# A change to a kernel

A Trainium2 kernel in Tile for eight cores. Each change is traced through the code before it is run; then its result is given, and at the end why.

## The inputs

From the reference program:

~~~python
kernel_name = 'mk_adj_resnorm_d2_adj_r2_4d058d'
~~~

The reference program's inputs, by name, type and shape, before any split over the cores:

~~~text
x: bfloat16 [3327, 256]
adj: bfloat16 [3327, 3327]
L0_gnn_Wks: bfloat16 [8, 256, 64]
L0_gnn_Wqs: bfloat16 [8, 256, 64]
L0_gnn_Wvs: bfloat16 [8, 256, 64]
L0_gnn_Wo: bfloat16 [8, 64, 256]
L1_gnn_W_sa: bfloat16 [256, 256]
L1_gnn_a_sa: bfloat16 [1, 512]
L1_gnn_W_gcnb: bfloat16 [256, 256]
L1_gnn_b_gcnb: bfloat16 [256]
L1_gnn_Wa: bfloat16 [1, 512]
L1_gnn_ba: bfloat16 [1]
L1_gnn_Wb: bfloat16 [1, 512]
L1_gnn_bb: bfloat16 [1]
~~~

## The kernel

This version passes the check below.

~~~python
import concourse.bass as bass
from concourse import mybir
F32 = mybir.dt.float32
BF = mybir.dt.bfloat16
ACTF = mybir.ActivationFunctionType
ALU = mybir.AluOpType
RG = [list(range(8))]
N = 3327
D = 256
Q = 416
NT = 26
EYE = 1.0078125
EB = 22
LO, HI = 1e-20, 1e30
FE = mybir.ALL_ENGINES
QB = [(0, 128), (128, 128), (256, 128), (384, 32)]
def input_shard_spec():
    return {}
def kernel(tc, ins, outs):
    nc = tc.nc
    x, adj, out = ins["x"], ins["adj"], outs[0]
    Wq, Wk, Wv, Wo = (ins["L0_gnn_W" + s] for s in ("qs", "ks", "vs", "o"))
    pool = tc.sbuf_pool(name="sb", bufs=1)
    psp = tc.psum_pool(name="ps", bufs=1)
    epool = tc.sbuf_pool(name="ep", bufs=1)
    with pool as sb, psp as ps, epool as ep:
        sched = tc.manual_schedule()
        sched.__enter__()
        pid = nc.sync.partition_id()
        pidv = nc.vector.partition_id()
        xq = sb.tile([128, 3, D], BF, name="xq")
        xq3 = sb.tile([32, D], BF, name="xq3")
        wq = sb.tile([128, 2, 8, 64], BF, name="wq")
        wk = sb.tile([128, 2, 8, 64], BF, name="wk")
        wv = sb.tile([128, 2, 8, 64], BF, name="wv")
        wo = sb.tile([128, 4, D + 8], BF, name="wo")
        xl = sb.tile([128, 2, D], BF, name="xl")
        arow = [(sb, ep)[k // 2].tile([104, 3328], BF, tag=("z", "u")[k // 2], bufs=2, name=f"arow{k}") for k in range(4)]
        arow3 = sb.tile([32, 3328], BF, tag="t3", name="arowl")
        blk = sb.tile([128, 3, 128], BF, name="blk")
        last = (pid * 2911 + 6) // 7 + 415
        def load_w(eng, w, src, h0, h1):
            for c in range(2):
                eng.dma_start(out=w[:, c, h0:h1], in_=src[h0:h1, c * 128:(c + 1) * 128, :].rearrange("h p k -> p h k"))
        for k in range(4):
            nc.vector.memset(arow[k][:, N:3328], 0.0)
        nc.vector.memset(arow3[:, N:3328], 0.0)
        load_w(nc.scalar, wk, Wk, 0, 2)
        load_w(nc.scalar, wv, Wv, 0, 2)
        nc.sync.dma_start(out=xq[:], in_=x[bass.ds(pid * Q, 384), :].rearrange("(b p) d -> p b d", p=128))
        nc.sync.dma_start(out=xq3[0:31, :], in_=x[bass.ds(pid * Q + 384, 31), :])
        nc.sync.dma_start(out=xq3[31:32, :], in_=x[bass.ds(last, 1), :])
        def load_adj(k):
            n = 103 if k == 3 else 104
            nc.sync.dma_start(out=arow[k][0:n, 0:N], in_=adj[bass.ds(pid * Q + 104 * k, n), :])
        load_adj(0)
        load_adj(1)
        ident = sb.tile([128, 128], BF, name="ident")
        eyec = sb.tile([128, 128], BF, name="eyec")
        ones = sb.tile([128, 128], BF, name="ones")
        identf = sb.tile([128, 128], F32, name="identf")
        epst = sb.tile([128, 1], F32, name="epst")
        s_all = sb.tile([128, 3, 4, 2], F32, name="s_all")
        nc.gpsimd.memset(ident[:], 0.0)
        nc.gpsimd.affine_select(out=ident[:], in_=ident[:], pattern=[[-1, 128]], compare_op=ALU.not_equal, fill=1.0, base=0, channel_multiplier=1)
        load_w(nc.gpsimd, wq, Wq, 0, 2)
        for r in range(8):
            n = 31 if r == 7 else 32
            nc.gpsimd.dma_start(out=xl[(r % 4) * 32:(r % 4) * 32 + n, r // 4, :], in_=x[Q * r + 384:Q * r + 384 + n, :])
        nc.gpsimd.dma_start(out=xl[127:128, 1, :], in_=x[N - 1:N, :])
        nc.vector.memset(ones[:], 1.0)
        nc.vector.memset(epst[:], 1e-5)
        nc.vector.memset(s_all[:], 1.0)
        mhalf = sb.tile([128, 1], F32, name="mhalf")
        nc.vector.memset(mhalf[:], -0.5)
        warm = sb.tile([128, 1], BF, name="warm")
        nc.scalar.activation(warm[:], epst[:], ACTF.Exp)
        nc.vector.tensor_scalar_mul(eyec[:], ident[:], EYE)
        nc.vector.tensor_copy(identf[:], ident[:])
        sel = sb.tile([128, 2], F32, name="sel")
        sel4 = sb.tile([128, 1], F32, name="sel4")
        for h in range(2):
            nc.vector.tensor_tensor(out=sel[:, h:h + 1], in0=identf[:, 32 * h:32 * h + 1], in1=identf[:, 64 + 32 * h:65 + 32 * h], op=ALU.add)
        nc.vector.tensor_tensor(out=sel4[:], in0=sel[:, 0:1], in1=sel[:, 1:2], op=ALU.add)
        def spsum(dt=F32, n=512, name="s"):
            return ps.tile([128, 2, n], dt, tag="s", bufs=3, name=name)
        flip = [0]
        def bank(dt=F32, name="bk"):
            flip[0] ^= 1
            return ps.tile([128, 512 if dt == F32 else 1024], dt, tag=("o", "sm")[flip[0]], bufs=1, name=name)
        def cp(eng, dst, src):
            (eng.copy if eng is nc.scalar else eng.tensor_copy)(dst, src)
        wps = bank(name="warmps")
        for i in range(34):
            nc.tensor.matmul(wps[:, 0:128], lhsT=ones[:], rhs=ones[:], start=True, stop=True)
        xqT = sb.tile([128, 2, Q], BF, name="xqT")
        xlT = sb.tile([128, 2, D], BF, name="xlT")
        for c in range(2):
            pt = spsum(BF, 1024)
            for b in range(3):
                nc.tensor.transpose(pt[:, 0, 128 * b:128 * b + 128], xq[:, b, 128 * c:128 * c + 128], ident[:])
            nc.tensor.transpose(pt[:, 0, 384:416], xq3[:, 128 * c:128 * c + 128], ident[0:32, 0:32])
            cp((nc.vector, nc.scalar)[c], xqT[:, c, :], pt[:, 0, 0:Q])
        qTs = sb.tile([128, 4, Q], BF, name="qT")
        qT = [qTs[:, p] for p in range(4)]
        kvs = [sb.tile([128, 768], BF, name=f"kvs{p}") for p in range(4)]
        kvs0 = kvs[0]
        kv = sb.tile([128, 4, 8, 768], BF, name="kv")
        kvg = [kv[:, p] for p in range(4)]
        kl = sb.tile([128, 4, D], BF, name="kl")
        vl = sb.tile([128, 4, D], BF, name="vl")
        def proj(dst, w, p, src, n, eng):
            t = bank()
            for c in range(2):
                nc.tensor.matmul(t[:, 0:n], lhsT=w[:, c, 2 * p:2 * p + 2, :].rearrange("p h k -> p (h k)"), rhs=src[:, c, 0:n], start=(c == 0), stop=(c == 1))
            cp(eng, dst, t[:, 0:n])
        proj(kvs0[:, 0:384], wk, 0, xqT, 384, nc.vector)
        t = bank()
        for b in range(3):
            for c in range(2):
                nc.tensor.matmul(t[:, 128 * b:128 * b + 128], lhsT=xqT[:, c, 128 * b:128 * b + 128], rhs=wv[:, c, 0:2].rearrange("p h k -> p (h k)"), start=(c == 0), stop=(c == 1))
        cp(nc.scalar, kvs0[:, 384:768], t[:, 0:384])
        cc_cm = tc.collective(replica_groups=RG, shared_outs=kvg, sems=5)
        cc = cc_cm.__enter__()
        incs = []
        def bc(i, dst, src, pat="R p f -> S p R f"):
            incs.append((i, cc.remote_dma_broadcast_einops(dst, src, remote_sem=cc.sems[i], repeat=pat), dst))
        bc(0, kvg[0][:, :, 0:384], kvs0[:, 0:384])
        bc(1, kvg[0][:, :, 384:768], kvs0[:, 384:768])
        nc.vector.tensor_copy(arow[2][0:1, 0:1], kvs0[0:1, 767:768])
        load_adj(2)
        load_adj(3)
        nc.sync.dma_start(out=arow[3][103:104, 0:N], in_=adj[bass.ds(last, 1), :])
        for w, src in ((wk, Wk), (wv, Wv), (wq, Wq)):
            load_w(nc.sync, w, src, 2, 8)
        nc.sync.dma_start(out=arow3[0:31, 0:N], in_=adj[bass.ds(pid * Q + 384, 31), :])
        nc.sync.dma_start(out=arow3[31:32, 0:N], in_=adj[bass.ds(last, 1), :])
        for b in range(3):
            nc.sync.dma_start(out=blk[:, b, :], in_=adj[bass.ds(pid * Q + 128 * b, 128), bass.ds(pid * Q + 128 * b, 128)])
        nc.sync.dma_start(out=wo[:, :, 0:D], in_=Wo[:, :, :].flatten().rearrange("(c p o) -> p c o", p=128, o=D))
        wsa = sb.tile([128, 2, D], BF, name="wsa")
        wgb = sb.tile([128, 2, 258], BF, name="wgb")
        asab = sb.tile([128, 2, D], BF, name="asab")
        w8 = sb.tile([128, 2, 8], BF, name="w8")
        w4, w4l = w8[:, :, 0:4], w8[:, :, 4:8]
        brow = sb.tile([1, 258], BF, name="brow")
        nc.sync.dma_start(out=wsa[:], in_=ins["L1_gnn_W_sa"][:, :].rearrange("(c p) o -> p c o", p=128))
        nc.sync.dma_start(out=wgb[:, :, 0:256], in_=ins["L1_gnn_W_gcnb"][:, :].rearrange("(c p) o -> p c o", p=128))
        with nc.allow_non_contiguous_dma(reason="small vectors"):
            for i, w in enumerate(("Wa", "Wb")):
                v = ins["L1_gnn_" + w][0, :].rearrange("(s c p) -> p s c", p=128, c=2)
                nc.sync.dma_start(out=wgb[:, :, 256 + i], in_=v[:, 0, :])
                nc.sync.dma_start(out=w4[:, :, 2 + i], in_=v[:, 1, :])
        nc.sync.dma_start(out=asab[:].rearrange("p a b -> p (a b)"), in_=ins["L1_gnn_a_sa"][0:1, :].to_broadcast([128, 512]))
        nc.sync.dma_start(out=brow[:, 0:256], in_=ins["L1_gnn_b_gcnb"][:].rearrange("(a b) -> a b", a=1))
        nc.sync.dma_start(out=brow[:, 256:257], in_=ins["L1_gnn_ba"][:].rearrange("(a b) -> a b", a=1))
        nc.sync.dma_start(out=brow[:, 257:258], in_=ins["L1_gnn_bb"][:].rearrange("(a b) -> a b", a=1))
        blk3 = sb.tile([32, 128], BF, name="blk3")
        svT = sb.tile([128, 4, 128], BF, name="svT")
        aT = sb.tile([128, NT, Q], BF, name="aT")
        al = sb.tile([104, 4, 2, 128], BF, name="al")
        def eye(k, eng):
            own = arow[k][:, bass.ds(pidv * Q + 104 * k, 104)]
            nc.vector.tensor_tensor(out=own, in0=own, in1=eyec[0:104, 0:104], op=ALU.max)
            eng.tensor_copy(al[:, k].rearrange("p j (r c) -> p (j r) c", c=32), arow[k][:].rearrange("p (r c) -> p r c", c=Q)[:, :, 384:416])
        def transpose_adj(k, engs, gs=(0, 1, 2)):
            for g in gs:
                pt = bank(BF, "pa")
                ts = list(range(9 * g, min(9 * g + 9, NT)))
                for i, t in enumerate(ts):
                    c0 = (t // 3) * Q + (t % 3) * 128
                    src = arow[k][:, c0:c0 + 128] if t < 24 else al[:, k, t - 24, :]
                    nc.tensor.transpose(pt[:, 104 * i:104 * i + 104], src, ident[0:104, 0:104])
                cp(engs[g], aT[:, ts[0]:ts[-1] + 1, 104 * k:104 * k + 104], pt[:, 0:104 * len(ts)].rearrange("p (a b) -> p a b", b=104))
        ats = sb.tile([128, 4, Q], BF, name="at")
        at = [ats[:, p] for p in range(4)]
        def kT(p, t):
            if t < 24:
                return kvg[p][:, t // 3, (t % 3) * 128:(t % 3) * 128 + 128]
            return kl[:, p, (t - 24) * 128:(t - 24) * 128 + 128]
        def vt(p, t):
            if t < 24:
                return kvg[p][:, t // 3, 384 + (t % 3) * 128:512 + (t % 3) * 128]
            return vl[:, p, (t - 24) * 128:(t - 24) * 128 + 128]
        acc = {}
        es = {}
        def qk(p, t):
            s = spsum(name="sc")
            for h in range(2):
                r = slice(64 * h, 64 * h + 64)
                nc.tensor.matmul(s[:, h, 0:Q], lhsT=kT(p, t)[r, :], rhs=qT[p][r, :], start=True, stop=True)
            e = es[p, t] = ep.tile([128, 2, Q], BF, tag="e", bufs=EB, name="e")
            nc.scalar.activation(e[:], s[:, :, 0:Q], ACTF.Exp, scale=0.125)
        def mask(p, t):
            e = es[p, t]
            nc.vector.tensor_tensor(out=e[:], in0=e[:], in1=aT[:, t:t + 1, :].to_broadcast([128, 2, Q]), op=ALU.mult)
        def av(p, t):
            if t == 0:
                acc[p] = (ps.tile([128, 512], F32, tag="o", bufs=1, name="o"), ps.tile([128, 512], F32, tag="sm", bufs=1, name="sm"))
            v = vt(p, t)
            for h in range(2):
                r = slice(64 * h, 64 * h + 64)
                nc.tensor.matmul(acc[p][0][r, 0:Q], lhsT=v[:, r], rhs=es[p, t][:, h, :], start=(t == 0), stop=(t == NT - 1))
            if t == NT - 1:
                oS = nrm[p] = [ep.tile([128, Q], F32, tag="oS", bufs=1, name="oS")]
                nc.vector.tensor_copy(oS[0][:], acc[p][0][:, 0:Q])
        def sums(p, t):
            for h in range(2):
                g = 32 * h + 64 * (t % 2)
                nc.tensor.matmul(acc[p][1][g:g + 32, 0:Q], lhsT=ones[:, 0:32], rhs=es[p, t][:, h, :], start=(t < 2), stop=(t >= NT - 2), tile_position=(0, g))
            if t == NT - 1:
                smS = ep.tile([128, Q], F32, tag="smS", bufs=1, name="smS")
                nrm[p].append(smS)
                if p < 3:
                    nc.vector.tensor_copy(smS[:], acc[p][1][:, 0:Q])
                else:
                    nc.scalar.copy(smS[:, 0:256], acc[p][1][:, 0:256])
                    nc.vector.tensor_copy(smS[:, 256:Q], acc[p][1][:, 256:Q])
        nrm = {}
        def norm_b(p):
            smS = nrm[p][1]
            st = spsum(name="st")[:, 0, 0:8]
            for b, (q0, n) in enumerate(QB):
                nc.tensor.matmul(st[0:n, 2 * b:2 * b + 2], lhsT=smS[:, q0:q0 + n], rhs=sel[:], start=True, stop=True)
            def post():
                sa = s_all[:, p].rearrange("p a b -> p (a b)")
                nc.vector.tensor_copy(sa[:, 0:6], st[:, 0:6])
                nc.vector.tensor_copy(sa[0:32, 6:8], st[0:32, 6:8])
                rr = ep.tile([128, 8], F32, tag="rr", bufs=2, name="rr")
                nc.vector.reciprocal(rr[:], sa)
                rp = ep.tile([128, 8, 64], F32, tag="rp", bufs=1, name="rp")
                nrm[p].append(rp)
                nc.vector.tensor_copy(rp[:], rr[:].unsqueeze(2).to_broadcast([128, 8, 64]))
            return post if p == 2 else post()
        def norm_c(p):
            oS, smS, rp = nrm[p]
            st = spsum(name="st")
            for b, (q0, n) in enumerate(QB):
                nc.tensor.transpose(st[:, 0, q0:q0 + n], rp[0:n, 2 * b:2 * b + 2, :].rearrange("p a b -> p (a b)"), identf[0:n, 0:n])
            def post():
                nc.vector.tensor_tensor(out=at[p], in0=oS[:], in1=st[:, 0, 0:Q], op=ALU.mult)
            return post if p == 2 else post()
        eye(0, nc.gpsimd)
        transpose_adj(0, (nc.scalar, nc.vector, nc.scalar))
        proj(qT[0], wq, 0, xqT, Q, nc.vector)
        eye(1, nc.gpsimd)
        transpose_adj(1, (nc.vector, nc.scalar, nc.vector))
        for i, inc, dst in incs:
            cc.wait_inc(cc.sems[i], inc, acquire=[dst])
        def xl_t():
            pt = bank(BF)
            for c in range(2):
                for j in range(2):
                    nc.tensor.transpose(pt[:, 256 * c + 128 * j:256 * c + 128 * j + 128], xl[:, j, 128 * c:128 * c + 128], ident[:])
            nc.vector.tensor_copy(xlT[:].rearrange("p a b -> p (a b)"), pt[:, 0:512])
        def mm(out, lhsT, rhs):
            for c in range(2):
                nc.tensor.matmul(out, lhsT=lhsT(c), rhs=rhs(c), start=(c == 0), stop=(c == 1))
        def w2(w, p):
            return lambda c: w[:, c, 2 * p:2 * p + 2, :].rearrange("p h k -> p (h k)")
        def kv_proj(p):
            t = spsum()
            mm(t[:, 0, 0:384], w2(wk, p), lambda c: xqT[:, c, 0:384])
            for b in range(3):
                mm(t[:, 1, 128 * b:128 * b + 128], lambda c: xqT[:, c, 128 * b:128 * b + 128], w2(wv, p))
            nc.vector.tensor_copy(kvs[p][:].rearrange("p (a b) -> p a b", b=384), t[:, :, 0:384])
        def ql_proj(p):
            t = spsum()
            if p:
                mm(t[:, 0, 0:Q], w2(wq, p), lambda c: xqT[:, c, :])
            mm(t[:, 1, 0:256], w2(wk, p), lambda c: xlT[:, c, :])
            for j in range(2):
                mm(t[:, 1, 256 + 128 * j:384 + 128 * j], lambda c: xlT[:, c, 128 * j:128 * j + 128], w2(wv, p))
            if p:
                nc.vector.tensor_copy(qT[p], t[:, 0, 0:Q])
            nc.vector.tensor_copy(kl[:, p, :], t[:, 1, 0:256])
            nc.vector.tensor_copy(vl[:, p, :], t[:, 1, 256:512])
        def eye_t(k, g):
            if g == 0:
                eye(k, nc.gpsimd)
            transpose_adj(k, (nc.vector,) * 3, (g,))
        def send(p):
            bc(p + 1, kvg[p], kvs[p][:])
            i, inc, dst = incs[-1]
            cc.wait_inc(cc.sems[i], inc, acquire=[dst])
        tiles = [(p, t) for p in range(4) for t in range(NT)]
        fill = {0: [xl_t], 2: [lambda: ql_proj(0)],
                7: [lambda: eye_t(2, 0)], 8: [lambda: eye_t(2, 1)], 9: [lambda: eye_t(2, 2)],
                10: [lambda: eye_t(3, 0), lambda: masks(3)], 11: [lambda: eye_t(3, 1), lambda: masks(6)], 12: [lambda: eye_t(3, 2), lambda: masks(9)],
                13: [lambda: masks(12)], 15: [lambda: kv_proj(1), lambda: send(1)], 17: [lambda: ql_proj(1)]}
        sfill = {4: [lambda: kv_proj(2), lambda: send(2)], 5: [lambda: ql_proj(2), lambda: small()], 6: [lambda: norm_b(0)], 7: [lambda: norm_c(0)],
                 8: [lambda: kv_proj(3), lambda: send(3), lambda: cc_cm.__exit__(None, None, None)], 9: [lambda: ql_proj(3)], 11: [lambda: norm_b(1)], 12: [lambda: norm_c(1), lambda: ex.update(woT=small_w())],
                 13: [lambda: small_t(), lambda: small_x(ex["woT"])], 15: [lambda: norm_b(2)], 16: [lambda: norm_c(2)]}
        srg = sb.tile([128, 8, 3], F32, name="srg")
        srd = nc.dram_tensor("srd", [256, 1], F32)
        x1d = nc.dram_tensor("x1d", [256, D], BF)
        ex = {}
        def open_x1():
            ex["x1g"] = [ep.tile([128, 8, D], BF, tag="u", bufs=2, name=f"x1g{b}") for b in range(2)] + [sb.tile([128, 8, D], BF, tag="t3", name="x1g2")]
            ex["cm"] = tc.collective(replica_groups=RG, shared_outs=[srg[:], *(g[:] for g in ex["x1g"]), srd[:, :], x1d[:, :]], sems=6)
            ex["cc"] = ex["cm"].__enter__()
        def bcx(i, dst, src, pat="R p f -> S p R f"):
            c = ex["cc"]
            inc = c.remote_dma_broadcast_einops(dst, src, remote_sem=c.sems[i], repeat=pat)
            c.wait_inc(c.sems[i], inc, acquire=[dst])
        masked = [0]
        def masks(hi):
            for i in range(masked[0], min(hi, len(tiles))):
                mask(*tiles[i])
            masked[0] = hi
        wlr = sb.tile([128, 2, 2], F32, name="wlr")
        junk = sb.tile([128, D], F32, name="junk")
        wlf = sb.tile([128, 2, 2], F32, name="wlf")
        wsum = sb.tile([128, 4], F32, name="wsum")
        wof = sb.tile([128, 4, 4], F32, name="wof")
        def small():
            a3 = arow3[:].rearrange("p (r c) -> p r c", c=Q)
            nc.vector.tensor_copy(blk3[:].rearrange("p (r c) -> p r c", c=32), a3[:, bass.ds(pidv // 4 * 4, 4), 384:416])
            g = nc.gpsimd
            for c in range(2):
                for i in range(2):
                    g.tensor_tensor(out=junk[:], in0=wsa[:, c, :], in1=asab[:, i, :], op=ALU.mult)
                    n = D
                    while n > 1:
                        n //= 2
                        o = junk[:, 0:n] if n > 1 else wlr[:, c, i:i + 1]
                        g.tensor_tensor(out=o, in0=junk[:, 0:n], in1=junk[:, n:2 * n], op=ALU.add)
            g.tensor_copy(w4[:, :, 0:2], wlr[:])
            g.memset(w4l, 0.0)
            g.tensor_tensor(out=wlf[:], in0=wlr[:], in1=w4[:, :, 0:2], op=ALU.subtract)
            g.tensor_copy(w4l[:, :, 0:2], wlf[:])
        def small_w():
            pt = spsum(BF, 1024, "pw")
            for c in range(2):
                for p in range(4):
                    nc.tensor.transpose(pt[:, 0, 512 * c + 128 * p:512 * c + 128 * p + 128], wo[:, p, 128 * c:128 * c + 128], ident[:])
            woT = ep.tile([128, 8, 128], BF, tag="rp", bufs=1, name="woT")
            nc.vector.tensor_copy(woT[:].rearrange("p a b -> p (a b)"), pt[:, 0, :])
            return woT
        def small_x(woT):
            t = spsum(name="wx")
            for p in range(5):
                k = 0
                for c in range(2):
                    for w in (w4, w4l):
                        nc.tensor.matmul(t[:, 0, 4 * p:4 * p + 4], lhsT=(woT[:, 4 * c + p, :] if p < 4 else ones[:]), rhs=w[:, c, :], start=(k == 0), stop=(k == 3))
                        k += 1
            nc.vector.tensor_copy(wof[:].rearrange("p a b -> p (a b)"), t[:, 0, 0:16])
            nc.vector.tensor_copy(wsum[:], t[:, 0, 16:20])
            nc.vector.tensor_copy(wo[:, :, D:D + 4], wof[:])
            nc.vector.tensor_tensor(out=wof[:], in0=wof[:], in1=wo[:, :, D:D + 4], op=ALU.subtract)
            nc.vector.tensor_copy(wo[:, :, D + 4:D + 8], wof[:])
        def small_t():
            pt = spsum(BF, 1024, "pa")
            for b in range(3):
                nc.tensor.transpose(pt[:, 0, 128 * b:128 * b + 128], blk[:, b, :], ident[:])
            nc.tensor.transpose(pt[:, 0, 384:416], blk3[:], ident[0:32, 0:32])
            nc.vector.tensor_copy(svT[:].rearrange("p a b -> p (a b)")[:, 0:Q], pt[:, 0, 0:Q])
        counts = [0, 0, 6, 6, 6, 8, 6, 6, 6, 4, 4, 6, 6, 6, 8, 6, 6]
        nxt = 0
        for j, n in enumerate(counts):
            group = tiles[nxt:nxt + n]
            nxt += n
            def scores(lo, hi):
                for i in range(lo, min(hi, len(tiles))):
                    qk(*tiles[i])
                    for f in fill.get(i, ()):
                        f()
            scores(6 * j, 6 * j + 3)
            for a in group:
                av(*a)
            scores(6 * j + 3, 6 * j + 6)
            for a in group:
                sums(*a)
            later = [f() for f in sfill.get(j, ())]
            if j >= 2:
                masks(6 * j + 6)
            for f in later:
                if callable(f):
                    f()
            if j == 14:
                open_x1()
        def yp(b):
            return (ya, yb)[b // 2][0:QB[b][1], b % 2, 0:D]
        def y_mm(y, b, first, ps_):
            q0, n = QB[b]
            y = y[0:n, b % 2, 0:D + 8]
            for p in ps_:
                nc.tensor.matmul(y, lhsT=at[p][:, q0:q0 + n], rhs=wo[:, p, :], start=(p == 0), stop=(p == 3))
                if p == 0:
                    nc.tensor.matmul(y[:, 0:D], lhsT=ident[0:n, 0:n], rhs=(xq[:, b, :] if b < 3 else xq3[:]), start=False, stop=False)
                    for c in range(2):
                        nc.tensor.matmul(y[:, D:D + 8], lhsT=xqT[:, c, q0:q0 + n], rhs=w8[:, c, :], start=False, stop=False)
        ok = sb.tile([128, 33], F32, name="ok")
        okb = sb.tile([128, 1], BF, name="okb")
        bad = sb.tile([1, 1], mybir.dt.int32, name="bad")
        sv = s_all[:].rearrange("p a b c -> p (a b c)")
        nc.vector.tensor_scalar(out=ok[:, 0:24], in0=sv, scalar1=LO, scalar2=None, op0=ALU.is_ge)
        nc.vector.scalar_tensor_tensor(out=ok[:, 0:24], in0=sv, scalar=HI, in1=ok[:, 0:24], op0=ALU.is_le, op1=ALU.mult)
        nc.vector.tensor_reduce(out=ok[:, 32:33], in_=ok[:, 0:24], op=ALU.min, axis=mybir.AxisListType.X)
        qk(3, 24)
        qk(3, 25)
        masks(len(tiles))
        for g in (range(90, 98), range(98, 101), range(101, 104)):
            for i in g:
                av(*tiles[i])
            for i in g:
                sums(*tiles[i])
        mv = [sb.tile([128, 4, 2], F32, name=f"mv{i}") for i in range(2)]
        for m in mv:
            nc.vector.memset(m[:], 1.0)
        rs = [sb.tile([128, 4], F32, name=f"rs{i}") for i in range(2)]
        nm = [sb.tile([128, 4], F32, name="nm")]
        x1f = sb.tile([128, 4, D], F32, tag="z", bufs=2, name="x1f")
        x1b = sb.tile([128, 4, D], BF, name="x1b")
        x1l = sb.tile([128, 2, D], BF, name="x1l")
        srl = sb.tile([128, 2], F32, name="srl")
        sx = sb.tile([128, 4, 4], F32, name="sx")
        lr = ep.tile([128, 4, 128], F32, tag="rp2", bufs=1, name="lr")
        x1g = ex["x1g"]
        def ln_stats(k, b, z, n):
            st = ep.tile([128, 6], F32, tag="st", bufs=4, name="st")
            nc.vector.bn_stats(st[0:n, :], z)
            nc.vector.bn_aggr(mv[k][0:n, b, :], st[0:n, :])
        def ln_apply(k, d, z, b, n, eng):
            if eng is nc.scalar:
                nc.scalar.activation(d, z, ACTF.Identity, scale=rs[k][0:n, b:b + 1], bias=nm[k][0:n, b:b + 1])
            else:
                eng.tensor_scalar(out=d, in0=z, scalar1=mv[k][0:n, b, 0:1], scalar2=rs[k][0:n, b:b + 1], op0=ALU.subtract, op1=ALU.mult)
        nc.scalar.activation(warm[:], epst[:], ACTF.Sqrt)
        oS, smS = nrm[3]
        st = ps.tile([128, 512], F32, tag="sm", bufs=1, name="st")
        QF = (0, 128, 256, 288)
        fp = spsum(name="fp")
        ya = spsum(name="ya")
        yb = spsum(name="yb")
        y_mm(ya, 0, True, range(3))
        for b, q0 in enumerate(QF):
            nc.tensor.matmul(st[:, Q + 2 * b:Q + 2 * b + 2], lhsT=smS[:, q0:q0 + 128], rhs=sel[:], start=True, stop=True)
        y_mm(ya, 1, True, range(3))
        y_mm(yb, 3, True, range(3))
        rr = ep.tile([128, 8], F32, tag="rr", bufs=2, name="rr")
        nc.vector.reciprocal(rr[:], st[:, Q:Q + 8])
        rp = ep.tile([128, 8, 64], F32, tag="rp", bufs=1, name="rp")
        nc.vector.tensor_copy(rp[:], rr[:].unsqueeze(2).to_broadcast([128, 8, 64]))
        nc.vector.tensor_scalar(out=ok[:, 24:32], in0=st[:, Q:Q + 8], scalar1=LO, scalar2=None, op0=ALU.is_ge)
        nc.vector.scalar_tensor_tensor(out=ok[:, 24:32], in0=st[:, Q:Q + 8], scalar=HI, in1=ok[:, 24:32], op0=ALU.is_le, op1=ALU.mult)
        nc.vector.tensor_reduce(out=okb[:], in_=ok[:, 24:33], op=ALU.min, axis=mybir.AxisListType.X)
        for b, q0 in enumerate(QF):
            nc.tensor.transpose(st[:, q0:q0 + 128], rp[:, 2 * b:2 * b + 2, :].rearrange("p a b -> p (a b)"), identf[:])
        y_mm(yb, 2, True, range(3))
        nc.tensor.matmul(fp[0:1, 0, 0:1], lhsT=okb[:], rhs=ones[:, 0:1], start=True, stop=True)
        def at3(b):
            q0, n = QB[b]
            nc.vector.tensor_tensor(out=at[3][:, q0:q0 + n], in0=oS[:, q0:q0 + n], in1=st[:, q0:q0 + n], op=ALU.mult)
        def stats0(b):
            n = QB[b][1]
            ln_stats(0, b, yp(b), n)
        def rstd0():
            r = rs[0][:]
            nc.scalar.activation(r, mv[0][:, :, 1], ACTF.Sqrt, bias=epst[:])
            t = ep.tile([128, 4, 4], F32, tag="st2", bufs=1, name="t")
            mu = mv[0][:, :, 0].unsqueeze(1).to_broadcast([128, 4, 4])
            nc.vector.tensor_tensor(out=t[:], in0=wsum[:].unsqueeze(2).to_broadcast([128, 4, 4]), in1=mu, op=ALU.mult)
            for k, op in ((0, ALU.subtract), (4, ALU.add)):
                lo = D + k
                nc.vector.tensor_tensor(out=t[:, :, 0:2], in0=ya[:, :, lo:lo + 4].rearrange("p b i -> p i b"), in1=t[:, :, 0:2], op=op)
                nc.vector.tensor_tensor(out=t[:, :, 2], in0=yb[:, 0, lo:lo + 4], in1=t[:, :, 2], op=op)
                nc.vector.tensor_tensor(out=t[0:32, :, 3], in0=yb[0:32, 1, lo:lo + 4], in1=t[0:32, :, 3], op=op)
            nc.vector.reciprocal(r, r)
            nc.vector.tensor_tensor(out=sx[:], in0=t[:], in1=r.unsqueeze(1).to_broadcast([128, 4, 4]), op=ALU.mult)
            nc.vector.scalar_tensor_tensor(out=nm[0][:], in0=mv[0][:, :, 0], scalar=-1.0, in1=r, op0=ALU.mult, op1=ALU.mult)
        def fallback():
            top = sb.tile([128, 2, Q], F32, tag="t2", name="top")[:]
            fb = sb.tile([128, 2, 2, Q], F32, tag="z", bufs=2, name="fb")
            sm, mb = fb[:, 0], fb[:, 1]
            bias = ep.tile([128, 1, Q], F32, tag="e", bufs=EB, name="bias")
            e = ep.tile([128, 2, Q], BF, tag="e", bufs=EB, name="fe")
            mx = ep.tile([128, 4], F32, tag="rr", bufs=2, name="mx")
            mxr = ep.tile([128, 4, 128], F32, tag="rp", bufs=1, name="mxr")
            tp, o, den = yb, acc[3][0], st
            qc = ep.tile([128, 1, Q], BF, tag="e", bufs=EB, name="qc")
            kc = ep.tile([128, 2, 128], BF, tag="e", bufs=EB, name="kc")
            def masked_scores(p, t):
                if isinstance(t, tuple):
                    r, b = t
                    src = kv[:, bass.ds(p, 1), bass.ds(r, 1), :].rearrange("p a r (c n) -> p (a r c) n", c=2)
                    nc.scalar.copy(kc[:], src[:, :, 128 * b:128 * b + 128])
                    a = aT[:, bass.ds(r * 3 + b, 1), :]
                else:
                    for i, w in enumerate((kl, vl)):
                        nc.scalar.copy(kc[:, i:i + 1, :], w[:, bass.ds(p, 1), 128 * (t - 24):128 * (t - 24) + 128])
                    a = aT[:, t:t + 1, :]
                for h in range(2):
                    r = slice(64 * h, 64 * h + 64)
                    nc.tensor.matmul(ya[:, h, 0:Q], lhsT=kc[r, 0, :], rhs=qc[r, 0, :], start=True, stop=True)
                nc.vector.tensor_scalar(out=bias[:], in0=a, scalar1=-1.0, scalar2=10.24, op0=ALU.add, op1=ALU.mult)
                nc.vector.scalar_tensor_tensor(out=bias[:], in0=bias[:], scalar=1e30, in1=bias[:], op0=ALU.mult, op1=ALU.min)
                nc.vector.tensor_tensor(out=sm, in0=ya[:, :, 0:Q], in1=bias[:].to_broadcast([128, 2, Q]), op=ALU.add)
            def largest(p, t):
                masked_scores(p, t)
                nc.vector.tensor_tensor(out=top, in0=top, in1=sm, op=ALU.max)
            def attend(p, t, first=False, last_=False):
                masked_scores(p, t)
                nc.vector.tensor_tensor(out=sm, in0=sm, in1=mb, op=ALU.subtract)
                nc.scalar.activation(e[:], sm, ACTF.Exp, scale=0.125)
                for h in range(2):
                    r = slice(64 * h, 64 * h + 64)
                    nc.tensor.matmul(o[r, 0:Q], lhsT=kc[:, 1, r], rhs=e[:, h, :], start=first, stop=last_)
                for h in range(2):
                    r = slice(64 * h, 64 * h + 64)
                    nc.tensor.matmul(den[r, 0:Q], lhsT=ones[:, 0:64], rhs=e[:, h, :], start=first, stop=last_)
            with tc.For_i(0, 4) as p:
                nc.vector.memset(top, -3e38)
                nc.vector.tensor_copy(qc[:], qTs[:, bass.ds(p, 1), :])
                with tc.For_i(0, 8) as r:
                    for b in range(3):
                        largest(p, (r, b))
                largest(p, 24)
                largest(p, 25)
                for h in range(2):
                    for b, q0 in enumerate(QF):
                        nc.tensor.transpose(tp[:, 0, 128 * b:128 * b + 128], top[:, h, q0:q0 + 128], identf[:])
                    nc.vector.tensor_reduce(out=mx[:], in_=tp[:, 0, :].rearrange("p (a b) -> p a b", b=128), op=ALU.max, axis=mybir.AxisListType.X)
                    nc.vector.tensor_copy(mxr[:], mx[:].unsqueeze(2).to_broadcast([128, 4, 128]))
                    for b, q0 in enumerate(QF):
                        nc.tensor.transpose(tp[:, 1, q0:q0 + 128], mxr[:, b, :], identf[:])
                    nc.vector.tensor_copy(mb[:, h, :], tp[:, 1, 0:Q])
                attend(p, 24, first=True)
                with tc.For_i(0, 8) as r:
                    for b in range(3):
                        attend(p, (r, b))
                attend(p, 25, last_=True)
                nc.vector.reciprocal(top[:, 0, :], den[:, 0:Q])
                nc.vector.tensor_tensor(out=ats[:, bass.ds(p, 1), :], in0=o[:, 0:Q].unsqueeze(1), in1=top[:, 0:1, :], op=ALU.mult)
            for b in range(4):
                y_mm((ya, yb)[b // 2], b, True, range(4))
        for b in range(4):
            at3(b)
        y_mm(ya, 0, False, (3,))
        y_mm(ya, 1, False, (3,))
        y_mm(yb, 2, False, (3,))
        y_mm(yb, 3, False, (3,))
        nc.vector.tensor_scalar(out=bad[:], in0=fp[0:1, 0, 0:1], scalar1=127.5, scalar2=None, op0=ALU.is_lt)
        for b in range(4):
            stats0(b)
        rstd0()
        def keep_warm(k):
            for i in range(k):
                nc.tensor.matmul(fp[:, 1, 0:Q], lhsT=ones[:], rhs=xqT[:, 0, :], start=True, stop=True)
        keep_warm(6)
        flag = nc.values_load(bad[0:1, 0:1], engines=FE, skip_runtime_bounds_check_because="a comparison gives 0 or 1")
        with tc.If(flag != 0, preferred_fallthrough_block=False):
            fallback()
            for b in range(4):
                stats0(b)
            rstd0()
        def apply0(b, eng):
            n = QB[b][1]
            ln_apply(0, x1b[0:n, b, :], yp(b), b, n, eng)
        slp = ps.tile([128, 512], F32, tag="sm", bufs=1, name="slp")
        keep_warm(2)
        apply0(0, nc.scalar)
        nc.vector.tensor_copy(lr[:], sx[:, 0, :].unsqueeze(2).to_broadcast([128, 4, 128]))
        apply0(1, nc.vector)
        bcx(0, srg[:], sx[:, 1, 0:3])
        bcx(2, x1g[0][:], x1b[:, 0, :])
        bcx(1, srd[:, :], sx[0:32, 1, 3:4], "R p f -> S (R p) f")
        bcx(3, x1g[1][:], x1b[:, 1, :])
        apply0(2, nc.scalar)
        apply0(3, nc.vector)
        nc.scalar.activation(warm[:], epst[:], ACTF.Exp)
        bcx(4, x1g[2][:], x1b[:, 2, :])
        bcx(5, x1d[:, :], x1b[0:32, 3, :], "R p f -> S (R p) f")
        ex["cm"].__exit__(None, None, None)
        nc.sync.dma_start(out=srl[:], in_=srd[:, :].rearrange("(j p) f -> p (j f)", p=128))
        nc.sync.dma_start(out=x1l[:], in_=x1d[:, :].rearrange("(j p) f -> p j f", p=128))
        for b, (q0, n) in enumerate(QB):
            nc.tensor.transpose(slp[:, q0:q0 + n], lr[0:n, b, :], identf[0:n, 0:n])
        keep_warm(4)
        for b in range(3):
            nc.vector.tensor_copy(aT[:, bass.ds(pidv * 3 + b, 1), 128 * b:128 * b + 128], svT[:, b:b + 1, :])
        nc.vector.tensor_copy(aT[:, bass.ds(pidv // 4 + 24, 1), 384:416], svT[:, 3:4, 0:32])
        def x1t(t):
            return x1g[t % 3][:, t // 3, :] if t < 24 else x1l[:, t - 24, :]
        order = [3 * r + b for b in range(3) for r in range(8)] + [24, 25]
        cl = sb.tile([128, 1, Q], BF, name="cl")
        nc.scalar.activation(cl[:, 0, :], slp[:, 0:Q], ACTF.Exp, scale=-0.01)
        def x1_res(b):
            n = QB[b][1]
            ln_apply(0, x1f[0:n, b, :], yp(b), b, n, nc.scalar)
        es = {}
        ets = []
        for g in range(NT // 2):
            a, b = order[2 * g:2 * g + 2]
            et = ep.tile([128, 2, Q], BF, tag="e", bufs=EB, name="et")
            es[a], es[b] = et[:, 0, :], et[:, 1, :]
            ets.append(et)
        POOL_E = (3, 5, 6, 8, 9, 11, 12)
        e1s = [ep.tile([128, 2, Q], BF, tag="e", bufs=EB, name="e1") for k in range(5)]
        def pre(g, eng):
            a, b = order[2 * g:2 * g + 2]
            eng.tensor_tensor(out=ets[g][:], in0=aT[:, a:b + 1:b - a, :], in1=cl[:].to_broadcast([128, 2, Q]), op=ALU.mult)
        for g in POOL_E:
            pre(g, nc.gpsimd)
        for g in range(3):
            pre(g, nc.vector)
        nsr = sb.tile([128, 26], F32, name="nsr")
        dsr = sb.tile([128, 26], F32, name="dsr")
        aA = spsum(name="aA")
        for i, t in enumerate(order):
            for c in range(2):
                nc.tensor.matmul(aA[:, c, 0:Q], lhsT=x1t(t)[:, 128 * c:128 * c + 128], rhs=aT[:, t, :], start=(i == 0), stop=(i == NT - 1))
        gA = sb.tile([128, 2, Q], BF, name="gA")
        gE = sb.tile([128, 2, Q], BF, name="gE")
        sES = sb.tile([128, Q], F32, name="sES")
        rden = sb.tile([128, 4], F32, name="rden")
        gate = sb.tile([128, 2, 4], F32, name="gate")
        nc.vector.memset(gate[:], 0.0)
        nc.vector.memset(rden[:], 1.0)
        t2 = sb.tile([128, 4, D], F32, tag="t2", name="t2")
        z2 = sb.tile([128, 4, D], F32, tag="z", bufs=2, name="z2")
        ob = sb.tile([128, 4, D], BF, name="ob")
        PARTS = [(0, 256), (256, 160)]
        aE = {}
        sE = {}
        fb = {}
        fa = {}
        def att(part, lo, hi, sums_):
            q0, n = PARTS[part]
            for i in range(lo, hi):
                t = order[i]
                for c in range(2):
                    nc.tensor.matmul(aE[part][:, c, 0:n], lhsT=x1t(t)[:, 128 * c:128 * c + 128], rhs=es[t][:, q0:q0 + n], start=(i == 0), stop=(i == NT - 1))
            for k in range(*sums_):
                q = 32 * (k % 4)
                nc.tensor.matmul(sE[part][q:q + 32, 0:n], lhsT=ones[:, 0:32], rhs=es[order[k]][:, q0:q0 + n], start=(k < 4), stop=(k >= NT - 4), tile_position=(0, q))
        def open_part(part):
            aE[part] = spsum(name="aE")
            sE[part] = ps.tile([128, 512], F32, tag=("o", "sm")[part], bufs=1, name="sE")
        def conv(b):
            q0, n = QB[b]
            f = fb[b // 2][0:n, b % 2, 0:D]
            for c in range(2):
                nc.tensor.matmul(f, lhsT=gA[:, c, q0:q0 + n], rhs=wgb[:, c, 0:D], start=(c == 0), stop=False)
            nc.tensor.matmul(f, lhsT=ones[0:1, 0:n], rhs=brow[:, 0:D], start=False, stop=True)
        def gates_mm():
            g = fb[0][:, 0, 264:272]
            for b, (q0, n) in enumerate(QB):
                o = g[0:n, 2 * b:2 * b + 2]
                for c in range(2):
                    nc.tensor.matmul(o, lhsT=gA[:, c, q0:q0 + n], rhs=wgb[:, c, 256:258], start=(c == 0), stop=False)
                nc.tensor.matmul(o, lhsT=ones[0:1, 0:n], rhs=brow[:, 256:258], start=False, stop=True)
        def gates():
            g = fb[0][:, 0, 264:272].rearrange("p (b i) -> p i b", i=2)
            nc.vector.tensor_tensor(out=gate[:, :, 0:3], in0=g[:, :, 0:3], in1=sx[:, 2:4, 0:3], op=ALU.add)
            nc.vector.tensor_tensor(out=gate[0:32, :, 3], in0=g[0:32, :, 3], in1=sx[0:32, 2:4, 3], op=ALU.add)
            nc.scalar.activation(gate[:], gate[:], ACTF.Tanh, scale=0.5)
            nc.vector.tensor_scalar(out=gate[:], in0=gate[:], scalar1=0.5, scalar2=0.5, op0=ALU.mult, op1=ALU.add)
        def gated(b):
            n = QB[b][1]
            nc.scalar.activation(t2[0:n, b, :], fb[b // 2][0:n, b % 2, 0:D], ACTF.Copy, scale=gate[0:n, 1, b:b + 1])
        def prep(part):
            q0, n = PARTS[part]
            nc.scalar.copy(gE[:, 0, q0:q0 + n], aE[part][:, 0, 0:n])
            nc.vector.tensor_copy(gE[:, 1, q0:q0 + n], aE[part][:, 1, 0:n])
            nc.vector.tensor_copy(sES[:, q0:q0 + n], sE[part][:, 0:n])
        def mix(b):
            q0, n = QB[b]
            f = fa[b // 2]
            for c in range(2):
                nc.tensor.matmul(f[0:n, b % 2, 0:D], lhsT=gE[:, c, q0:q0 + n], rhs=wsa[:, c, :], start=(c == 0), stop=(c == 1))
        def den(b):
            q0, n = QB[b]
            nc.tensor.matmul(fa[b // 2][0:n, b % 2, D:D + 1], lhsT=sES[:, q0:q0 + n], rhs=sel4[:], start=True, stop=True)
        def out_a(part):
            r = rden[:, 2 * part:2 * part + 2]
            for b in (2 * part, 2 * part + 1):
                n = QB[b][1]
                nc.vector.tensor_scalar_add(rden[0:n, b:b + 1], fa[part][0:n, b % 2, D:D + 1], 1e-5)
            nc.vector.reciprocal(r, r)
            nc.vector.tensor_tensor(out=r, in0=r, in1=gate[:, 0, 2 * part:2 * part + 2], op=ALU.mult)
            for b in (2 * part, 2 * part + 1):
                n = QB[b][1]
                z = z2[0:n, b, :]
                nc.vector.scalar_tensor_tensor(out=z, in0=fa[part][0:n, b % 2, 0:D], scalar=rden[0:n, b:b + 1], in1=t2[0:n, b, :], op0=ALU.mult, op1=ALU.add)
                nc.scalar.activation(z, z, ACTF.Tanh, scale=0.5)
        def out_b(part):
            for b in (2 * part, 2 * part + 1):
                n = QB[b][1]
                z = z2[0:n, b, :]
                nc.vector.scalar_tensor_tensor(out=z, in0=z, scalar=0.5, in1=x1f[0:n, b, :], op0=ALU.mult, op1=ALU.add)
                ln_stats(1, b, z, n)
            r = rs[1][:, 2 * part:2 * part + 2]
            nc.vector.tensor_scalar_add(r, mv[1][:, 2 * part:2 * part + 2, 1], 1e-5)
            nc.gpsimd.tensor_tensor(out=r, in0=r, in1=mhalf[:].to_broadcast([128, 2]), op=ALU.pow)
            for b in (2 * part, 2 * part + 1):
                n = QB[b][1]
                ln_apply(1, ob[0:n, b, :], z2[0:n, b, :], b, n, nc.vector)
                send_out(b)
        og = kv[:, 1].rearrange("p r (b d) -> p r b d", b=3)
        od = nc.dram_tensor("od", [256, D], BF)
        def send_out(b):
            c = occ
            dst, src, pat = (og[:, :, b, :], ob[:, b, :], "R p f -> S p R f") if b < 3 else (od[:, :], ob[0:32, 3, :], "R p f -> S (R p) f")
            inc = c.remote_dma_broadcast_einops(dst, src, remote_sem=c.sems[b], repeat=pat)
            c.wait_inc(c.sems[b], inc, acquire=[dst])
        def store(b):
            if b < 3:
                r7 = out[7 * Q + 128 * b:7 * Q + 128 * b + 128, :]
                nc.sync.dma_start(out=out[0:7 * Q, :].rearrange("(r q) d -> r q d", q=Q)[:, 128 * b:128 * b + 128, :].rearrange("r q d -> q r d"), in_=og[:, 0:7, b, :])
                nc.sync.dma_start(out=r7, in_=og[:, 7, b, :])
            else:
                nc.scalar.dma_start(out=out[0:7 * Q, :].rearrange("(r q) d -> r q d", q=Q)[:, 384:416, :], in_=od[0:224, :].rearrange("(r q) d -> r q d", q=32))
                nc.scalar.dma_start(out=out[7 * Q + 384:N, :], in_=od[224:255, :])
        nc.scalar.activation(nsr[:, 0:24], srg[:].rearrange("p r b -> p (r b)"), ACTF.Copy, scale=-1.0)
        nc.scalar.activation(dsr[:, 0:24], srg[:].rearrange("p r b -> p (r b)"), ACTF.Exp, scale=-0.01)
        with tc.collective(replica_groups=RG, shared_outs=[og, od[:, :]], sems=4) as occ:
            for i, t in enumerate(order):
                if i == 22:
                    nc.scalar.activation(nsr[:, 24:26], srl[:], ACTF.Copy, scale=-1.0)
                    nc.scalar.activation(dsr[:, 24:26], srl[:], ACTF.Exp, scale=-0.01)
                    nc.scalar.copy(gA[:, 0, :], aA[:, 0, 0:Q])
                    nc.scalar.copy(gA[:, 1, :], aA[:, 1, 0:Q])
                e1t = e1s[i // 2 % 5]
                nc.scalar.activation(e1t[:, i % 2, :], slp[:, 0:Q], ACTF.Exp, bias=nsr[:, t:t + 1], scale=-1.0)
                nc.vector.tensor_scalar(out=es[t], in0=es[t], scalar1=dsr[:, t:t + 1], scalar2=None, op0=ALU.mult)
                if i % 2 == 1:
                    g = i // 2 + 3
                    if g < NT // 2 and g not in POOL_E:
                        pre(g, nc.vector)
                    nc.vector.tensor_tensor(out=ets[i // 2][:], in0=ets[i // 2][:], in1=e1t[:], op=ALU.min)
                if 9 <= i < 13:
                    x1_res(i - 9)
            open_part(0)
            att(0, 0, 13, (0, 12))
            fb[0] = spsum(name="fb")
            conv(0)
            gates_mm()
            conv(1)
            gates()
            gated(0)
            gated(1)
            att(0, 13, NT, (12, NT))
            prep(0)
            open_part(1)
            att(1, 0, 8, (0, 0))
            fa[0] = spsum(name="fa")
            mix(0)
            mix(1)
            den(0)
            den(1)
            out_a(0)
            out_b(0)
            fb[1] = spsum(name="fb")
            conv(2)
            conv(3)
            gated(2)
            gated(3)
            store(0)
            store(1)
            att(1, 8, 13, (0, 12))
            att(1, 13, NT, (12, NT))
            prep(1)
            fa[1] = spsum(name="fa")
            mix(2)
            mix(3)
            den(2)
            den(3)
            out_a(1)
            out_b(1)
            store(3)
            store(2)
        sched.__exit__(None, None, None)
~~~

## The check

Each version is built for the chip and then run in the instruction-level simulator with its race detector on. The run must end, and the outputs must be finite and agree with the reference within bounds. A version can fail by a data race, a semaphore race, a deadlock, NaN or inf, wrong values, a read of memory that it has not written, or a refusal by the build. The simulator fills memory that was never written with NaN and refuses most reads of bytes that still belong to an earlier tile. Tile gives a tile its slot at its first write; tiles of one tag take their slots in the order in which the code first writes them, while other ready work may be reordered; a deadlock over slots is found when the kernel is built.

## Change 1, to the kernel above

~~~diff
--- before.py
+++ after.py
@@ -640,31 +640,26 @@
             sE[part] = ps.tile([128, 512], F32, tag=("o", "sm")[part], bufs=1, name="sE")
         def conv(b):
             q0, n = QB[b]
-            f = fb[b // 2][0:n, b % 2, 0:D]
-            for c in range(2):
-                nc.tensor.matmul(f, lhsT=gA[:, c, q0:q0 + n], rhs=wgb[:, c, 0:D], start=(c == 0), stop=False)
-            nc.tensor.matmul(f, lhsT=ones[0:1, 0:n], rhs=brow[:, 0:D], start=False, stop=True)
-        def gates_mm():
-            g = fb[0][:, 0, 264:272]
-            for b, (q0, n) in enumerate(QB):
-                o = g[0:n, 2 * b:2 * b + 2]
-                for c in range(2):
-                    nc.tensor.matmul(o, lhsT=gA[:, c, q0:q0 + n], rhs=wgb[:, c, 256:258], start=(c == 0), stop=False)
-                nc.tensor.matmul(o, lhsT=ones[0:1, 0:n], rhs=brow[:, 256:258], start=False, stop=True)
-        def gates():
-            g = fb[0][:, 0, 264:272].rearrange("p (b i) -> p i b", i=2)
-            nc.vector.tensor_tensor(out=gate[:, :, 0:3], in0=g[:, :, 0:3], in1=sx[:, 2:4, 0:3], op=ALU.add)
-            nc.vector.tensor_tensor(out=gate[0:32, :, 3], in0=g[0:32, :, 3], in1=sx[0:32, 2:4, 3], op=ALU.add)
-            nc.scalar.activation(gate[:], gate[:], ACTF.Tanh, scale=0.5)
-            nc.vector.tensor_scalar(out=gate[:], in0=gate[:], scalar1=0.5, scalar2=0.5, op0=ALU.mult, op1=ALU.add)
+            f = fb[b // 2][0:n, b % 2, 0:D + 2]
+            for c in range(2):
+                nc.tensor.matmul(f, lhsT=gA[:, c, q0:q0 + n], rhs=wgb[:, c, :], start=(c == 0), stop=False)
+            nc.tensor.matmul(f, lhsT=ones[0:1, 0:n], rhs=brow[:], start=False, stop=True)
+        def gates(part):
+            lo = 2 * part
+            for b in (lo, lo + 1):
+                n = QB[b][1]
+                nc.vector.tensor_tensor(out=gate[0:n, :, b], in0=fb[part][0:n, b % 2, D:D + 2], in1=sx[0:n, 2:4, b], op=ALU.add)
+            g = gate[:, :, lo:lo + 2]
+            nc.scalar.activation(g, g, ACTF.Tanh, scale=0.5)
+            nc.vector.tensor_scalar(out=g, in0=g, scalar1=0.5, scalar2=0.5, op0=ALU.mult, op1=ALU.add)
         def gated(b):
             n = QB[b][1]
             nc.scalar.activation(t2[0:n, b, :], fb[b // 2][0:n, b % 2, 0:D], ACTF.Copy, scale=gate[0:n, 1, b:b + 1])
         def prep(part):
             q0, n = PARTS[part]
+            nc.vector.tensor_copy(sES[:, q0:q0 + n], sE[part][:, 0:n])
             nc.scalar.copy(gE[:, 0, q0:q0 + n], aE[part][:, 0, 0:n])
-            nc.vector.tensor_copy(gE[:, 1, q0:q0 + n], aE[part][:, 1, 0:n])
-            nc.vector.tensor_copy(sES[:, q0:q0 + n], sE[part][:, 0:n])
+            (nc.vector.tensor_copy if part == 0 else nc.scalar.copy)(gE[:, 1, q0:q0 + n], aE[part][:, 1, 0:n])
         def mix(b):
             q0, n = QB[b]
             f = fa[b // 2]
@@ -674,30 +669,30 @@
             q0, n = QB[b]
             nc.tensor.matmul(fa[b // 2][0:n, b % 2, D:D + 1], lhsT=sES[:, q0:q0 + n], rhs=sel4[:], start=True, stop=True)
         def out_a(part):
-            r = rden[:, 2 * part:2 * part + 2]
-            for b in (2 * part, 2 * part + 1):
+            lo = 2 * part
+            r = rden[:, lo:lo + 2]
+            for b in (lo, lo + 1):
                 n = QB[b][1]
                 nc.vector.tensor_scalar_add(rden[0:n, b:b + 1], fa[part][0:n, b % 2, D:D + 1], 1e-5)
             nc.vector.reciprocal(r, r)
-            nc.vector.tensor_tensor(out=r, in0=r, in1=gate[:, 0, 2 * part:2 * part + 2], op=ALU.mult)
-            for b in (2 * part, 2 * part + 1):
+            nc.vector.tensor_tensor(out=r, in0=r, in1=gate[:, 0, lo:lo + 2], op=ALU.mult)
+            for b in (lo, lo + 1):
                 n = QB[b][1]
                 z = z2[0:n, b, :]
                 nc.vector.scalar_tensor_tensor(out=z, in0=fa[part][0:n, b % 2, 0:D], scalar=rden[0:n, b:b + 1], in1=t2[0:n, b, :], op0=ALU.mult, op1=ALU.add)
                 nc.scalar.activation(z, z, ACTF.Tanh, scale=0.5)
-        def out_b(part):
-            for b in (2 * part, 2 * part + 1):
-                n = QB[b][1]
-                z = z2[0:n, b, :]
-                nc.vector.scalar_tensor_tensor(out=z, in0=z, scalar=0.5, in1=x1f[0:n, b, :], op0=ALU.mult, op1=ALU.add)
-                ln_stats(1, b, z, n)
-            r = rs[1][:, 2 * part:2 * part + 2]
-            nc.vector.tensor_scalar_add(r, mv[1][:, 2 * part:2 * part + 2, 1], 1e-5)
-            nc.gpsimd.tensor_tensor(out=r, in0=r, in1=mhalf[:].to_broadcast([128, 2]), op=ALU.pow)
-            for b in (2 * part, 2 * part + 1):
-                n = QB[b][1]
-                ln_apply(1, ob[0:n, b, :], z2[0:n, b, :], b, n, nc.vector)
-                send_out(b)
+        def out_b(b):
+            n = QB[b][1]
+            z = z2[0:n, b, :]
+            nc.vector.scalar_tensor_tensor(out=z, in0=z, scalar=0.5, in1=x1f[0:n, b, :], op0=ALU.mult, op1=ALU.add)
+            ln_stats(1, b, z, n)
+            r = rs[1][0:n, b:b + 1]
+            nc.vector.tensor_scalar_add(r, mv[1][0:n, b, 1:2], 1e-5)
+            nc.gpsimd.tensor_tensor(out=r, in0=r, in1=mhalf[0:n, :], op=ALU.pow)
+        def out_c(b):
+            n = QB[b][1]
+            ln_apply(1, ob[0:n, b, :], z2[0:n, b, :], b, n, nc.vector)
+            send_out(b)
         og = kv[:, 1].rearrange("p r (b d) -> p r b d", b=3)
         od = nc.dram_tensor("od", [256, D], BF)
         def send_out(b):
@@ -734,41 +729,47 @@
                     x1_res(i - 9)
             open_part(0)
             att(0, 0, 13, (0, 12))
+            att(0, 13, NT, (12, NT))
             fb[0] = spsum(name="fb")
             conv(0)
-            gates_mm()
+            prep(0)
+            gates(0)
             conv(1)
-            gates()
             gated(0)
             gated(1)
-            att(0, 13, NT, (12, NT))
-            prep(0)
             open_part(1)
-            att(1, 0, 8, (0, 0))
+            att(1, 0, 2, (0, 0))
             fa[0] = spsum(name="fa")
+            den(0)
+            den(1)
             mix(0)
             mix(1)
-            den(0)
-            den(1)
             out_a(0)
-            out_b(0)
+            for b in range(2):
+                out_b(b)
+            for b in range(2):
+                out_c(b)
+            att(1, 2, 13, (0, 12))
             fb[1] = spsum(name="fb")
             conv(2)
             conv(3)
+            gates(1)
             gated(2)
             gated(3)
             store(0)
             store(1)
-            att(1, 8, 13, (0, 12))
             att(1, 13, NT, (12, NT))
             prep(1)
             fa[1] = spsum(name="fa")
+            den(2)
+            den(3)
             mix(2)
             mix(3)
-            den(2)
-            den(3)
             out_a(1)
-            out_b(1)
+            out_b(2)
+            out_b(3)
+            out_c(2)
+            out_c(3)
+            store(2)
             store(3)
-            store(2)
         sched.__exit__(None, None, None)
~~~

### Trace

1. The diff, hunk by hunk.
   - `conv` now writes `0:D + 2` (258 columns) of `fb[b // 2]` from `wgb[:, c, :]` and `brow[:]`.
   - `gates_mm` is removed. `gates(part)` reads columns 256:258 of both banks of `fb[part]`.
   - `prep` copies `sES` first, and for part 1 uses ScalarE for the second half of `gE`.
   - `out_a` only renames `lo`. `out_b` is split per block, with a `[n, 1]` pow on GpSimd, and `out_c` applies and sends.
   - The call order of `att`, `conv`, `prep`, `gates`, `den`, `mix`, `out_*` and `store` changes. PSUM tags touched are "s" (3 slots of two banks), "o" and "sm".

2. Widened `conv`. 258 fp32 columns are 1032 bytes, inside one 2 KiB bank. `wgb` is `[128, 2, 258]`, loaded at 0:256 and then at 256 and 257 by `wgb[:, :, 256 + i]`. `brow` is `[1, 258]`, loaded at 0:256, 256:257 and 257:258. Every operand byte has a writer. The group is c = 0 with `start`, c = 1, then the bias with `stop`, alone in its bank `b % 2`. This closes as legal.

3. Does each read in `gates(part)` follow its write? For part 0 the loop visits b = 0 and b = 1:
   - b = 0: n = 128, in0 is `fb[0][0:128, 0, 256:258]`, written by `conv(0)`.
   - b = 1: n = 128, in0 is `fb[0][0:128, 1, 256:258]`. Its only writer is `conv(1)`, since `f = fb[b // 2][0:n, b % 2, 0:D + 2]` selects bank 1 only for b = 1 (and b = 3, which belongs to `fb[1]`).

   The new call order is `fb[0] = spsum(name="fb")`, `conv(0)`, `prep(0)`, `gates(0)`, `conv(1)`, `gated(0)`, `gated(1)`. So `gates(0)` is traced before `conv(1)`.

4. Could dependency tracking put `conv(1)` before that read? Dependencies come from access history in the order in which the code issues instructions. At the b = 1 addition, the recorded writer of this tile is `conv(0)`, in bank 0. `conv(1)` comes afterwards, so it becomes a write after a read and is made to wait for the VectorE addition. The order is fixed the wrong way round, which also means the pair is ordered and is not a race.

5. What do those bytes hold? `fb[0]` gets its slot at `conv(0)`'s first matmul. Tag "s" has three slots, filled many times earlier (`sc`, `st`, `ya`, `yb` and others). Around this point the sequence is fp, ya, yb, aA, aE (part 0), fb (part 0). aA replaces one of the first three, and aE and fb take the others once `x1_res` and the other last `y` readers are done. Bank 1 of fb's slot therefore still carries an earlier tile's bytes; `yp(b)`, for instance, used `ya` or `yb` up to column 264. Nothing of the new tile has written partitions 0:128 of bank 1, columns 256:258. The simulator refuses a VectorE read of bytes that still belong to an earlier tile, and if it had no earlier owner the bytes would be never-written. The finding is on every schedule.

6. Was this covered before? The removed `gates_mm` wrote all four blocks' gate pre-activations into bank 0, columns 264:272, ahead of `gates()`. Its removal takes away the writer that made `gates()` independent of `conv(1)`. In the later `gates(1)`, both `conv(2)` and `conv(3)` precede it, so part 1 is right: b = 3 reads `fb[1][0:32, 1, 256:258]`, written by `conv(3)` with n = 32.

7. Slots of "s" in the new order. Live after `conv(0)`: aE0, fb0; aA is already released by the two `gA` copies at i = 22. aE1 takes aA's slot. fa0 needs aE0's release, and `prep(0)` comes earlier. fb1 needs fb0's release, given by `gated(0)`, `gated(1)` and `gates(0)`, all earlier. fa1 needs fa0, released by `out_a(0)`. No cycle appears. Tag "o" for sE0 and "sm" for sE1 each have earlier readers that are already issued; sE1 follows `slp`, last read by the `e1t` loop.

8. `den` before `mix`. `den(0)` writes column 256 with `start` and `stop`; `mix(0)` then starts a group on columns 0:256 of the same bank. The Trainium skill's PSUM page says `first_mm` clears bits, not data, so column 256 keeps its value and nothing accumulates on it again. Clean.

9. `att(1, 0, 2)` then `att(1, 2, 13, (0, 12))` then 13 to 26: `start` only at i = 0, `stop` only at i = 25; sums k = 0..11 and 12..25, each once. The intervening `den`, `mix` and `conv` use other tiles, hence other banks.

10. `out_b(b)`: r is `[n, 1]` and `mhalf[0:n, :]` is `[n, 1]`, both SBUF, so GpSimd touches no PSUM. For b = 3, n = 32 and `mv[1][0:32, 3, 1:2]` is written by `bn_aggr`. `out_c` follows. `prep(1)` with ScalarE reads PSUM into bf16 SBUF, which is allowed. `sems[b]` is still used once per b.

11. Weighing: only step 3 fails, and it fails on every schedule, before any output is sent. Whatever the stale contents, the first event is VectorE reading unwritten bytes of the new `fb` tile. Wrong gate values for block 1 would only be a consequence if the read were allowed. The forecast is a failure by a read of memory that this tile has not written.

Verdict before the run: it reads memory that it has not written, or goes out of bounds (chance of passing: 3 in 100).

### Result

The version read memory that it had not written, or went out of bounds.

~~~text
concourse.bass_interp.WorkerFailure: Worker process crashed during simulation: 1 (exit code 1), 2 (exit code 1), 3 (exit code 1), 4 (exit code 1), 5 (exit code 1), 6 (exit code 1), 7 (exit code 1), 8 (exit code 1)
Worker 1 raised RuntimeError: Attempt to read data for psum tensor fb_2343 (id: 156) accessed memory that's potentially conflicting with
- sc_1609 (line 86, id: 142)
- yb_1744 (line 86, id: 151)
~~~

## Why change 1 failed

Another version passed the same check. Against the failing version:

~~~diff
--- before.py
+++ after.py
@@ -733,8 +733,8 @@
             fb[0] = spsum(name="fb")
             conv(0)
             prep(0)
+            conv(1)
             gates(0)
-            conv(1)
             gated(0)
             gated(1)
             open_part(1)
~~~

`gates(0)` loops over blocks 0 and 1 and adds `fb[part][0:n, b % 2, D:D + 2]`. For b = 1 that is bank 1, columns 256:258, partitions 0:128 of the new `fb` tile. The only writer there is `conv(1)`, whose `f = fb[b // 2][0:n, b % 2, 0:D + 2]` covers those columns. The change issues it after `gates(0)`, so it can only follow the read. `conv(0)` wrote bank 0.

The message fits: `fb_2343` conflicts with `sc_1609` and `yb_1744`, both tag "s". `y_mm` for block 3 wrote 264 columns of `yb` bank 1 on 32 partitions, and `qk` wrote 416 columns of each `sc` bank on all 128. So the old bytes plausibly belong to both tiles. The message prints no instruction, but the passing version moves only `conv(1)` ahead of `gates(0)`, and the one read that this gives an earlier writer is the block 1 addition.

The passing kernel was protected by `gates_mm()`, which wrote all four blocks' gate columns into bank 0 before `gates()`.

Moving `conv(1)` above `gates(0)` gives every byte read a writer first, so it cures the fault. The deciding rule, that most reads of bytes of an earlier tile are refused, comes from the check, and the message shows it for this read. A chip would be harmed (not run): the Trainium skill's PSUM page says nothing resets PSUM data, so block 1's gates would use stale values.

The trace in hindsight. The forecast was right. Step 3 decided it: "`gates(0)` is traced before `conv(1)`". Step 5 holds two false phrases. "The sequence is fp, ya, yb" is the order of the `spsum` calls; by first write, which gives the slot, it is `ya`, `yb`, `fp`, because the first matmul into `fp` comes after those into `ya` and `yb`. The other is "`yp(b)`, for instance, used `ya` or `yb` up to column 264". `yp(b)` takes `0:D`, 256 columns; it is `y_mm` that writes `0:D + 8`, 264. The cause stands, because `y_mm` and `qk` both wrote columns 256:258.

Step 7's "fa1 needs fa0" is a guess, since the printed lines do not fix which free slot is taken. It could also take aE1's, released by `prep(1)`. Both releases come earlier. The message settles that `fb` followed `yb` and `sc`. The passing repair settles, for the check, the doubts over slots, `den` before `mix`, and `out_b`.

To carry over. When a change merges a separate matmul group into per-block ones, as the gate columns went from `gates_mm` into `conv`, check for each block that its writer is issued before the first combined read; here the loop read two banks and only one had been written.
